# A change to a kernel

A Trainium2 kernel in raw Bass. Each change is traced through the code before it is run; then its result is given, and at the end why.

## The inputs

From the reference program:

~~~python
kernel_name = 'mk_adaln_attn_ffn_d2_seqx_r4_9a46e1'
~~~

The reference program's inputs, by name, type and shape:

~~~text
x: float32 [8, 512, 256]
cond_512: float32 [8, 128]
itok_BxS_0_999: int32 [8, 512]
itok_BxS_0_4: int32 [8, 512]
cond_64: float32 [8, 64]
fside_Bx32_0: float32 [8, 32]
mask_BxS_ik0: int32 [8, 512]
L0_cond_k_aff_w: float32 [256, 128]
L0_cond_k_aff_b: float32 [256]
L0_cond_k_w: float32 [256, 256]
L0_cond_k_b: float32 [256]
L0_cond_o_aff_w: float32 [256, 128]
L0_cond_o_aff_b: float32 [256]
L0_cond_o_w: float32 [256, 256]
L0_cond_o_b: float32 [256]
L0_attn_w_qkv: float32 [768, 256]
L0_attn_b_qkv: float32 [768]
L0_attn_w1_write: float32 [64, 256]
L0_attn_w2_write: float32 [64, 256]
L0_attn_w1_read: float32 [64, 256]
L0_attn_w2_read: float32 [64, 256]
L0_attn_w_out: float32 [256, 256]
L0_attn_b_out: float32 [256]
L0_attn_decay_logits: float32 [16]
L0_attn_bias_scale: float32 [16]
L0_cond2_pw_g: float32 [250, 256]
L0_cond2_pw_b: float32 [250, 256]
L0_cond2_cp_g: float32 [5, 256]
L0_cond2_cp_b: float32 [5, 256]
L0_cond2_tm_g: float32 [5, 256]
L0_cond2_tm_b: float32 [5, 256]
L0_cond2_ms_g: float32 [3, 256]
L0_cond2_ms_b: float32 [3, 256]
L0_cond2_mem_W1: float32 [128, 256]
L0_cond2_mem_b1: float32 [256]
L0_cond2_mem_W2: float32 [256, 256]
L0_cond2_mem_b2: float32 [256]
L0_cond2_mem_g: float32 [256]
L0_cond2_mem_be: float32 [256]
L0_cond2_noi_W1: float32 [64, 256]
L0_cond2_noi_b1: float32 [256]
L0_cond2_noi_W2: float32 [256, 256]
L0_cond2_noi_b2: float32 [256]
L0_cond2_noi_g: float32 [256]
L0_cond2_noi_be: float32 [256]
L0_cond2_res_W1: float32 [32, 256]
L0_cond2_res_b1: float32 [256]
L0_cond2_res_W2: float32 [256, 256]
L0_cond2_res_b2: float32 [256]
L0_cond2_res_g: float32 [256]
L0_cond2_res_be: float32 [256]
L0_cond2_int_W1: float32 [1536, 256]
L0_cond2_int_b1: float32 [256]
L0_cond2_int_W2: float32 [256, 256]
L0_cond2_int_b2: float32 [256]
L0_cond2_int_g: float32 [256]
L0_cond2_int_be: float32 [256]
L0_cond2_aw: float32 [6]
L0_ffn_Wr: float32 [256, 8]
L0_ffn_br: float32 [8]
L0_ffn_W1: float32 [8, 256, 1024]
L0_ffn_b1: float32 [8, 1024]
L0_ffn_W2: float32 [8, 1024, 256]
L0_ffn_b2: float32 [8, 256]
L1_cond_down_project: float32 [256, 64]
L1_cond_down_gamma: float32 [128, 64]
L1_cond_down_beta: float32 [128, 64]
L1_cond_up_project: float32 [64, 256]
L1_cond_up_gamma: float32 [128, 256]
L1_cond_up_beta: float32 [128, 256]
L1_attn_Wq: float32 [256, 256]
L1_attn_bq: float32 [256]
L1_attn_Wk: float32 [256, 256]
L1_attn_bk: float32 [256]
L1_attn_Wv: float32 [256, 256]
L1_attn_bv: float32 [256]
L1_attn_Wo: float32 [256, 256]
L1_attn_bo: float32 [256]
L1_attn_orf: float32 [64, 16]
L1_cond2_W_dec: float32 [128, 7710]
L1_cond2_b_dec: float32 [7710]
L1_cond2_V: float32 [30, 256]
L1_ffn_weight_q: int8 [256, 256]
L1_ffn_weight_scale: float32 [256]
L1_ffn_bias: float32 [256]
~~~

## The kernel

This version passes the check below. Parts that the changes do not touch are left out, as marked.

~~~python
from contextlib import ExitStack
import numpy as np
import concourse.bass as bass
from concourse import mybir
F32 = mybir.dt.float32
BF16 = mybir.dt.bfloat16
I32 = mybir.dt.int32
I8 = mybir.dt.int8
U32 = mybir.dt.uint32
ALU = mybir.AluOpType
ACT = mybir.ActivationFunctionType
X = mybir.AxisListType.X
P = 128
B, S, D = 8, 512, 256
T = S // P
K2 = D // P
H, DH = 16, 16
HG = 4
# ... lines 19 to 23 left out
M = 64
# ... lines 25 to 28 left out
NOFF = 6
# ... lines 30 to 40 left out
def offsets(fields):
    out, at = {}, 0
    for name, n in fields:
        out[name] = (at, at + n)
        at += n
    return out, at
def spread(ap, at, n, step=0):
    dims = [list(d) for d in ap.ap]
    dims.insert(at, [step, n])
    return bass.AP(ap.tensor, ap.offset, dims)
def program(nc, a, out, scratch_kind="Internal", parts="ABC"):
# ... lines 52 to 62 left out
    with top:
        def sb_in(ctx, name, shape, dt=F32):
            return ctx.enter_context(nc.sbuf_tensor(name, shape, dt))
        bank = [top.enter_context(nc.psum_tensor(f"bank{i}", [P, 512], F32)) for i in range(8)]
# ... lines 67 to 69 left out
        class Sems:
            def __init__(self, ctx, prefix):
                self.ctx, self.prefix, self.by = ctx, prefix, {}
            def __call__(self, name):
                if name not in self.by:
                    self.by[name] = self.ctx.enter_context(nc.semaphore(f"{self.prefix}_{name}"))
# ... lines 76 to 88 left out
        if True:
            l0 = ExitStack()
            with l0:
# ... lines 92 to 94 left out
                wvl = sb("wvl", [P, K2, 2 * D])
# ... lines 96 to 116 left out
                with st:
# ... lines 118 to 163 left out
                    with sctx:
                        s = Sems(sctx, "s0")
                        with nc.Block() as block:
                            @block.sync
                            def _(sp):
                                for dst, name in ((cond, "cond"), (affw, "affw"), (affb, "affb"), (kow, "kow"),
                                                  (dlr, "dlr"), (cst, "cst"), (ident, "ident")):
                                    sp.dma_start(dst[:], a[name]).then_inc(s("load1"), 16)
                                sp.dma_start(rows[:], spread(a["rows0"], 0, P)).then_inc(s("load1"), 16)
                                for dst, name in ((posd, "posd"), (low, "low"), (w1all, "w1all"), (m1, "m1"), (m2, "m2"),
                                                  (ib1, "ib1"), (wqk, "wqk")):
                                    sp.dma_start(dst[:], a[name]).then_inc(s("load2"), 16)
                                sp.dma_start(mrow[:], spread(a["mrow"], 0, B)).then_inc(s("load2"), 16)
                                for dst, name in ((dgu, "dgu"), (wdc, "wdc"), (bdc, "bdc"), (bdl, "bdl"), (vv, "vv")):
                                    sp.dma_start(dst[:], a[name]).then_inc(s("load3"), 16)
                                for dst, name in ((wvl, "wvl"), (wout, "wout"), (wint2, "wint2"), (wr, "wr"),
                                                  (obcol, "obcol"), (sel, "sel"), (tri, "tri"), (negb, "negb"), (identb, "identb"), (bvcol, "bvcol")):
                                    sp.dma_start(dst[:], a[name]).then_inc(s("load4"), 16)
# ... lines 182 to 290 left out
                            def _(act):
# ... lines 292 to 307 left out
                                for v in range(3):
                                    last = act.activation(fack[:, :, v], lnd[:, H:H + HG], ACT.Exp, scale=float(P * v))
                                last.then_inc(s("pow_ok"), 1)
# ... lines 311 to 316 left out
                                for g in range(NG):
                                    act.wait_ge(s("ut_mm"), g + 1)
                                    act.copy(ut[:, g, :], bank[UT_BANK[g]][0:KR, :]).then_inc(s("ut_ok"), 1)
# ... lines 320 to 322 left out
                            def _(dve):
# ... lines 324 to 340 left out
                                for w in range(2):
                                    last = dve.tensor_tensor(style2[:, w], sty[:, w], sty[:, w], ALU.mult)
                                last.then_inc(s("sq_ok"), 1)
# ... lines 344 to 356 left out
                                for at, j in ((2, 5), (4, 1), (6, 0)):
                                    done(dve.tensor_scalar(wint[:, at:at + K2, :], w1all[:, K2 * j:K2 * j + K2, :],
# ... lines 359 to 376 left out
                                for j in range(3):
                                    last = dve.tensor_tensor(g1[:, j, :], bank[3 + j][0:B, 0:D], mrow[:, j, 0, :], ALU.add)
                                last.then_inc(s("g1_pre"), 1)
# ... lines 380 to 394 left out
                                for j in range(3):
                                    last = dve.bn_aggr(mmv[:, j, 0:2], mstat[:, j, :])
                                last.then_inc(s("mvar"), 1)
# ... lines 398 to 444 left out
                pts = kx[:].rearrange("p t f -> p (t f)")[:, 0:T * D].rearrange("p (t f) -> p t f", t=T)
                vp = sb("vp", [P, T, H // 2, 3 * DH])
                v_of = lambda t, c: vp[:, t, :, 2 * DH * c:2 * DH * c + DH]
# ... lines 448 to 450 left out
                NPR = 4
# ... lines 452 to 457 left out
                def blocks(g, at, n):
                    ap = kk[:, g, at * P:(at + 1) * P]
                    return ap if n == 1 else bass.AP(ap.tensor, ap.offset, [list(ap.ap[0]), [(T + 1) * P, n], list(ap.ap[-1])])
                tiles_of = lambda src, n: src[:, 0:P] if n == 1 else src[:, 0:n * P].rearrange("p (n k) -> p n k", k=P)
# ... lines 462 to 471 left out
                pc3 = sb("pc3", [P, 8])
                gac = sb("gac", [P, T, 2 * D])
                gb = sb("gb", [P, T, 4 * D])
                gbf = gb[:].rearrange("p t f -> p (t f)")
                aT3 = gbf[:, 0:K2 * S].rearrange("p (m s) -> p m s", m=K2)
                rT = gbf[0:H // 2, 2 * K2 * S:2 * K2 * S + S]
                hT = gbf[:, K2 * S:2 * K2 * S].rearrange("p (m s) -> p m s", m=K2)
                cat = sb("cat", [P, 8, S])
                aT2 = cat[:].rearrange("p n s -> p (n s)")[:, T * SLOTS:T * SLOTS + K2 * S].rearrange("p (m s) -> p m s", m=K2)
                nA = sb("nA", [P, T, D])
                xN = nA
                nB = sb("nB", [P, T, D])
                stat = sb("stat", [P, T, 6])
                mv = sb("mv", [P, T, 4])
                pe8 = sb("pe8", [P, 8, T, E])
                picks = sb("picks", [P, T, E], BF16)
                sm = sb("sm", [P, 16, T])
                gi = sb("gi", [P, 4, T])
                sx = sb("sx", [P, 3, 2, T])
                sidx = sb("sidx", [P, 2, T], I32)
# ... lines 492 to 498 stand in the diff
                JOBS = [(e, lo, hi) for lo, hi in ((0, 3), (3, ST)) for e in range(E)]
                JT = [hi - lo for _, lo, hi in JOBS]
                tiles_upto = lambda k: sum(JT[0:k])
                W1, W2, RT = K2 * HID, KH * D, 3
                ew1 = [v.rearrange("p (m h) -> p m h", m=K2) for v in (big[:, 0:W1], kkf[:, 0:W1])]
                ew2 = [v.rearrange("p (m f) -> p m f", m=KH) for v in (big[:, W1:W1 + W2], kkf[:, W1:W1 + W2])]
                eb1 = [big[:, W1 + W2 + KH * n:W1 + W2 + KH * n + KH] for n in range(2)]
                eb2 = [exf[:, RT * D:RT * D + D], abf[:, 0:D]]
                er = [v.rearrange("p (t f) -> p t f", f=D) for v in (exf[:, 0:RT * D], abf[:, D:D + RT * D])]
                at = W1 + W2
                hid = kkf[:, at:at + KH * RT * P].rearrange("p (m r) -> p m r", m=KH)
                at += KH * RT * P
                yy = [kkf[:, at + n * RT * D:at + (n + 1) * RT * D].rearrange("p (t f) -> p t f", f=D) for n in range(2)]
                at = D + RT * D
                eb = [abf[:, at + n * K2 * RT * P:at + (n + 1) * K2 * RT * P].rearrange("p (m r) -> p m r", m=K2) for n in range(2)]
                buf_e = buf_d[0:E * ROWS].rearrange("(e t p) d -> e p t d", p=P, t=ST)
                y_e = y_d.rearrange("(e t p) d -> e p t d", p=P, t=ST)
                def expert_first(e, lo, hi, n):
                    return ((er[n][:, 0:hi - lo], buf_e[e][:, lo:hi]), (eb1[n], a["eb1"][e]), (ew1[n], a["eW1"][e]))
                def expert_second(e, n):
                    return ((ew2[n], a["eW2"][e]), (eb2[n], spread(a["eb2"][e, :], 0, P)))
                def iteration(b1, b2, b3):
                    lctx = ExitStack()
                    with lctx:
# ... lines 523 to 537 left out
                        with nc.Block() as block:
                            @block.sync
                            def _(sp):
# ... lines 541 to 548 left out
                                def expert_loads():
                                    def store(k):
                                        e, lo, hi = JOBS[k]
                                        sp.wait_ge(s("e_y_ok"), tiles_upto(k + 1))
                                        sp.dma_start(y_e[e][:, lo:hi], yy[k % 2][:, 0:hi - lo]).then_inc(s(f"e_out{k % 2}"), 16)
                                    for k in range(1, len(JOBS)):
# ... lines 555 to 559 left out
                                        for dst, src in expert_first(*JOBS[k], n):
                                            sp.dma_start(dst, src).then_inc(s(f"e_w1_in{n}"), 16)
                                        if k >= 2:
                                            sp.wait_ge(s("e_y_ok"), tiles_upto(k - 1))
                                        for dst, src in expert_second(JOBS[k][0], n):
                                            sp.dma_start(dst, src).then_inc(s(f"e_w2_in{n}"), 16)
# ... lines 566 to 578 left out
                                if b1 is None and b2 is not None:
                                    for dst, src in expert_first(*JOBS[0], 0) + expert_second(JOBS[0][0], 0):
                                        sp.dma_start(dst, src).then_inc(s("e_pre"), 16)
# ... lines 582 to 594 left out
                            def _(pool):
                                def gather(src, dst, k):
                                    for t in range(T):
                                        if k:
                                            pool.wait_ge(s(f"gath{t}"), 16 * k)
                                        pool.indirect_dma_start(
                                            out=dst[:, t, :], out_offset=None, in_=src,
                                            in_offset=bass.IndirectOffsetOnAxis(ap=ids[:, k * T + t:k * T + t + 1].bitcast(U32), axis=0))\
                                            .then_inc(s(f"gath{t}"), 16)
                                if b2 is not None:
                                    pool.memset(cT[:, :, 0:1], 0.0).then_inc(s("c0_ok"), 1)
                                    for t in range(T):
                                        last = pool.memset(vp[:, t, :, DH:2 * DH], 0.0)
                                    last.then_inc(s("gap_ok"), 1)
# ... lines 609 to 613 left out
                                def products(t):
                                    for n, (lo, hi) in enumerate(PARTS):
                                        if t:
                                            pool.wait_ge(s("sc_low"), 2 * (t - 1) + n + 1)
                                        pool.tensor_tensor(prod[:, lo:hi], spread(kx[:, t, 0:D], 1, hi - lo),
                                                           spread(kx[:, t, DH * lo:DH * lo + D], 1, hi - lo, DH), ALU.mult)\
# ... lines 620 to 645 left out
                                if b1 is not None:
# ... lines 647 to 652 left out
                                    for d in range(1, 8):
                                        last = pool.tensor_copy(sc[:, :, H - d, 0:H], sc[:, :, d, H - d:2 * H - d])
                                    last.then_inc(s("sc_full"), 1)
                                    pool.wait_ge(s("ex_ok"), 1)
                                    for t in range(T):
                                        for c in range(2):
                                            if t:
                                                pool.wait_ge(s("pv_used"), 4 * (t - 1) + 2 * (c + 1))
                                            kv = kx[:, t, c * P:c * P + P].rearrange("p (h d) -> p h d", d=DH)
                                            pool.tensor_tensor(pv[:, c * P:(c + 1) * P, :].rearrange("p (h d) o -> p o h d", d=DH),
                                                               spread(ex[:, t, :, 8 * c:8 * c + 8], 3, DH), spread(kv, 1, H, DH), ALU.mult)\
# ... lines 664 to 667 left out
                                if b3 is not None:
                                    pool.wait_ge(s("sidx_ok"), 1)
                                    for k in range(2):
                                        for t in range(T):
                                            pool.indirect_dma_start(
                                                out=buf_d, out_offset=bass.IndirectOffsetOnAxis(ap=sidx[:, k, t:t + 1].bitcast(U32), axis=0),
# ... lines 674 to 681 left out
                            def _(pe):
# ... lines 683 to 710 left out
                                def router_stream():
                                    srcs = ((x1, None, "x"), (gb[:, :, 2 * D:3 * D], "tt_ok", "t"), (nB, "h_ok", "h"),
                                            (gac[:, :, 0:D], "ss_ok", "s"))
                                    for n, (src, ready, at) in enumerate(srcs):
                                        yield AT[at]
# ... lines 716 to 720 left out
                                        for m in range(K2):
                                            for t in range(T):
                                                mm = pe.transpose(bank[SIDE[m]][:, t * P:(t + 1) * P], src[:, t, m * P:(m + 1) * P], ident[:])
# ... lines 724 to 806 left out
                                    first(1, *range(KH))
                                    turned(2)
                                    yield 28
                                    second(1, 0)
                                    yield 33
                                    second(1, 1, 2)
                                    first(2, 0, 1)
                                    yield 43
                                    first(2, 2)
                                    yield 47
                                    first(2, *range(3, KH))
                                    turned(3)
                                    yield 55
                                    second(2, 0, 1, 2)
                                    for k in range(3, len(JOBS)):
                                        first(k, *range(KH))
                                        if k + 1 < len(JOBS):
                                            turned(k + 1)
                                        second(k, *range(JT[k]))
                                now = lambda m, t: cT[:, m, 1 + t * P:1 + (t + 1) * P]
                                before = lambda m, t: cT[:, m, t * P:(t + 1) * P]
# ... lines 828 to 847 stand in the diff
                                        for side in range(2):
                                            n = 2 * g + side
                                            if g >= 2:
                                                pe.wait_ge(s(f"qkT_ok{g % 2}"), side + 1)
                                            for t in range(T):
                                                src = qk[:, t, side, HG * g:HG * g + HG, :].rearrange("p h r -> p (h r)")
                                                mm = pe.transpose(bank[n % 4][:, t * P:(t + 1) * P], src, ident[:])
                                            mm.then_inc(s("qkT_mm"), 1)
                                    pe.wait_ge(s("qkT_ok0"), 4)
                                    pe.wait_ge(s("qkT_ok1"), 4)
                                    pe.wait_ge(s("gap_ok"), 1)
                                def row_of(u):
                                    return units[u][0] // HG, 32 * (units[u][0] % HG)
                                def incidence(u):
                                    i = units[u][1]
                                    g, r = row_of(u)
                                    k = long_before[u]
                                    if k >= 2:
                                        pe.wait_ge(s("inc_used"), k - 1)
                                    if k % 2:
                                        pe.wait_ge(s("inc_mm"), k)
# ... lines 869 to 902 left out
                                def values(u):
# ... lines 904 to 907 left out
                                    for j in range(i + 1):
                                        for x in range(2):
                                            p, c = units[u + x][0] // 2, units[u + x][0] % 2
                                            r = 32 * (p % HG)
                                            mm = pe.matmul(bank[5][r:r + 32, i * P:(i + 1) * P], vp[:, j, p, DH * c:DH * c + 2 * DH],
# ... lines 913 to 916 left out
                                    pe.wait_ge(s("inc_used"), H // 2 + 4 if c == 0 else H)
                                    for t in range(T):
                                        mm = pe.transpose(bank[2][0:H // 2, t * P:(t + 1) * P], rinv[:, t, 8 * c:8 * c + 8], ident[:])
                                    mm.then_inc(s("rT_mm"), 1)
                                def broadcast_sums(c):
                                    pe.wait_ge(s("rT_ok"), c + 1)
                                    pe.matmul(bank[2][:], sel[:], rT, start=True, stop=True).then_inc(s("rb_mm"), 1)
                                def unit(u):
                                    if u + 2 < N:
                                        scores(u + 2)
                                    turn(u)
                                    turn(u + 1)
                                    if u:
                                        values(u - 2)
                                    if u == N // 2 + 4:
                                        turn_sums(0)
                                    if u == N // 2 + 8:
                                        broadcast_sums(0)
                                side = started(*[g() for g, on in ((router_stream, b3), (token_stream, b1)) if on is not None])
                                if experts:
                                    side += started(expert_stream())
# ... lines 938 to 943 stand in the diff
                                    scores(0)
                                interleave(unit, side)
                                if b2 is not None:
                                    turn_sums(1)
                                    values(N - 2)
                                    broadcast_sums(1)
                                    pe.wait_ge(s("att_ok"), 2)
                                    for c in range(2):
                                        for t in (2 * c, 2 * c + 1):
                                            for m in range(K2):
                                                mm = pe.matmul(bank[c][:, (t % 2) * D:(t % 2 + 1) * D], aT2[:, m, t * P:(t + 1) * P],
                                                               wout[:, m, :], start=(m == 0), stop=(m == K2 - 1))
                                        mm.then_inc(s("out_mm"), 1)
                            @block.scalar
                            def _(act):
                                done, settle = chain_of(act, s("act_own"))
                                def token_stream():
                                    yield AT["kx"]
                                    act.wait_ge(s("kx_half"), 1)
                                    act.copy(kx[:, :, D:2 * D], kx[:, :, 0:D]).then_inc(s("kx_dup"), 1)
                                    yield AT["ex"]
                                    act.wait_ge(s("ex_in"), 1)
                                    act.activation(ex[:], ex[:], ACT.Exp, scale=0.25).then_inc(s("ex_ok"), 1)
                                    yield AT["turn1_out"]
                                    for m in range(K2):
                                        act.wait_ge(s("aT_mm"), m + 1)
                                        act.copy(aT1[:, m, :], bank[SIDE[m]][:]).then_inc(s("aT_ok"), 1)
# ... lines 971 to 977 stand in the diff
                                        act.activation(cT[:, o, 1:S + 1], bank[SIDE[o]][:], ACT.Identity,
                                                       bias=obcol[:, o:o + 1], scale=pc1[:, 4 + o:5 + o])
                                def router_stream():
                                    sd = lambda n: act.activation(mv[:, :, 2:3], mv[:, :, 1:2], ACT.Sqrt, bias=eps_ln[:, 0:1])\
                                        .then_inc(s(f"sd{n}"), 1)
                                    def out_of_bank(n):
                                        for m in range(K2):
                                            act.wait_ge(s("cat_mm"), 2 * n + m + 1)
                                            act.copy(cat[:, 2 * n + m, :], bank[SIDE[m]][:]).then_inc(s("cat_ok"), 1)
                                    yield AT["x"]
                                    act.wait_ge(s("var1"), 1)
                                    sd(1)
                                    yield AT["kxmm"]
                                    out_of_bank(0)
                                    yield AT["sd2"]
                                    act.wait_ge(s("var2"), 1)
                                    sd(2)
                                    yield AT["t_out"]
                                    out_of_bank(1)
                                    yield AT["h_out"]
# ... lines 998 to 1043 left out
                                def turned(u):
                                    n = (units[u][1] + 1) * P
                                    act.wait_ge(s("turn_mm"), u + 1)
                                    if u >= 3:
                                        act.wait_ge(s("val_mm"), (u - 3) // 2 + 1)
                                    act.copy(prT[:, u % 3, 0:n], bank[3 + u % 2][:, 0:n]).then_inc(s("prT_ok"), 1)
                                def raw_out(c):
                                    act.wait_ge(s("val_mm"), (c + 1) * N // 4)
                                    act.copy(aT2[:, c, :], bank[5][:]).then_inc(s("raw_ok"), 1)
                                def sums_out(c):
                                    act.wait_ge(s("rT_mm"), c + 1)
                                    act.copy(rT, bank[2][0:H // 2, :]).then_inc(s("rT_ok"), 1)
                                def unit(u):
                                    for x in (u, u + 1):
                                        if x + 2 < N:
                                            exps(x + 2)
                                        turned(x)
                                    if u == N // 2:
                                        raw_out(0)
                                    if u == N // 2 + 6:
                                        sums_out(0)
                                side = started(*[g() for g, on in ((router_stream, b3), (token_stream, b1)) if on is not None])
                                if experts:
# ... lines 1067 to 1083 stand in the diff
                                        act.copy(qT[:, g, :], bank[(2 * g) % 4][:]).then_inc(s("qkT_ok0"), 1)
                                        act.wait_ge(s("qkT_mm"), 2 * g + 2)
                                        src = bank[(2 * g + 1) % 4]
                                        for at, n, v in KEYS:
                                            last = act.activation(blocks(g, at, n), tiles_of(src, n), ACT.Copy, scale=fack[:, g, v:v + 1])
                                        last.then_inc(s("qkT_ok0"), 1)
                                advance(side, -1)
                                if b2 is not None:
                                    exps(0)
                                    exps(1)
                                interleave(unit, side)
                                if b2 is not None:
                                    sums_out(1)
                                    raw_out(1)
                            @block.vector
                            def _(dve):
                                done, settle = chain_of(dve, s("dve_own"))
                                def token_weights():
                                    done(dve.tensor_copy(pc1[:], pcol[:, b1, :]))
                                    settle()
                                    for m in range(K2):
# ... lines 1105 to 1109 left out
                                def token_stream():
                                    yield AT["kx"]
                                    dve.wait_ge(s("kx_mm"), 1)
                                    for c in range(2):
                                        last = dve.tensor_tensor(kx[:, 2 * c:2 * c + 2, 0:D],
                                                                 bank[SIDE[c]][:].rearrange("p (t f) -> p t f", t=2),
                                                                 spread(row("kb"), 1, 2), ALU.add)
                                    last.then_inc(s("kx_half"), 1)
                                    for t in range(T):
                                        for n, (lo, hi) in enumerate(PARTS):
                                            yield AT["sums"][2 * t + n]
                                            dve.wait_ge(s("prod_ok"), 2 * t + n + 1)
                                            dve.tensor_reduce(sc[:, t, lo:hi, 0:H], prod[:, lo:hi].rearrange("p o (h d) -> p o h d", d=DH),
# ... lines 1123 to 1129 left out
                                    for t in range(T):
                                        last = dve.tensor_tensor(ex[:, t], sc[:, t, :, 0:H], spread(mx[:, t, :], 1, H), ALU.subtract)
                                    last.then_inc(s("ex_in"), 1)
# ... lines 1133 to 1148 left out
                                    nv = nA1.rearrange("p t (h d) -> p (t h) d", d=DH)
                                    dve.tensor_tensor(nv, nv, spread(rs[:].rearrange("p t h -> p (t h)"), 2, DH), ALU.mult)\
                                        .then_inc(s("on_ok"), 1)
                                def moments(src, var):
                                    for t in range(T):
                                        done(dve.bn_stats(stat[:, t, :], src[:, t, :]))
                                    settle()
                                    for t in range(T):
                                        last = dve.bn_aggr(mv[:, t, 0:2], stat[:, t, :])
                                    last.then_inc(s(var), 1)
                                def normed(dst, src, sd, ready=None):
# ... lines 1160 to 1162 left out
                                    for t in range(T):
                                        ins = dve.tensor_scalar(dst[:, t, :], src[:, t, :], mv[:, t, 0:1], mv[:, t, 3:4],
# ... lines 1165 to 1170 left out
                                def affine(dst, src, gain, off, second, ready):
                                    done(dve.tensor_tensor(dst[:], src, gain, ALU.mult))
                                    yield second
                                    settle()
                                    dve.tensor_tensor(dst[:], dst[:], off, ALU.add).then_inc(s(ready), 1)
                                    dve.wait_ge(s(ready), 1)
                                def router_stream():
# ... lines 1178 to 1235 left out
                                    for k in range(2):
                                        yield AT["place"] + 2 * k
                                        at, keep = sm[:, 6 + k], sm[:, 8 + k]
                                        step(dve.tensor_tensor(q(7), q(6), q(1 + k), ALU.mult))
                                        step(dve.tensor_reduce(at, q(7), X, ALU.add))
                                        step(dve.tensor_scalar(keep, at, float(CAP), None, ALU.is_lt))
                                        step(dve.tensor_scalar(at, at, float(CAP - 1), None, ALU.min))
# ... lines 1243 to 1247 left out
                                        step(dve.tensor_tensor(gi[:, 2 + k], sm[:, 12], at, ALU.add))
# ... lines 1249 to 1254 left out
                                def expert_stream():
# ... lines 1256 to 1271 left out
                                                .then_inc(s("e_y_ok"), 1)
                                    yield -4
                                    rows_in(0)
                                    yield 7
                                    rows_in(1)
                                    yield 10
                                    rows_out(0, 0, 1, 2)
                                    yield 12
                                    rows_in(2)
                                    yield 30
                                    rows_out(1, 0)
                                    yield 40
                                    rows_out(1, 1)
                                    yield 43
                                    rows_out(1, 2)
                                    yield 53
                                    rows_in(3)
                                    yield 62
                                    for k in range(2, len(JOBS)):
                                        if 3 < k + 1 < len(JOBS):
                                            rows_in(k + 1)
# ... lines 1293 to 1299 stand in the diff
                                        for c, lo, n in ((0, 0, 3), (1, 3, 2), (2, 5, 1)):
                                            done(dve.tensor_tensor(dst[:, :, :, lo:lo + n], spread(u[:, :, :, c], 3, n), v[:, :, :, c + 1:4], ALU.mult))
                                    settle()
                                    done(dve.tensor_tensor(la, la, lb, ALU.subtract))
                                    settle()
                                    done(dve.tensor_tensor(lb, la, la, ALU.mult))
                                    settle()
                                    dve.tensor_reduce(ln[:], lb, X, ALU.add).then_inc(s("len2"), 1)
                                    done(dve.tensor_tensor(la, la, spread(sign[:], 1, T), ALU.mult))
                                    dve.wait_ge(s("len_ok"), 1)
                                    done(dve.tensor_scalar(ln[:], ln[:], 1e-12, None, ALU.max))
                                    settle()
                                    done(dve.reciprocal(ln[:], ln[:]))
                                    settle()
                                    done(dve.tensor_tensor(lf[:, 0], ln[:, :, 0:H], spread(facr[:], 1, T), ALU.mult))
                                    done(dve.tensor_tensor(lf[:, 1], ln[:, :, 0:H], spread(row("bs"), 1, T), ALU.mult))
                                    done(dve.tensor_tensor(lf[:, 2], ln[:, :, H:2 * H], spread(facw[:], 1, T), ALU.mult))
                                    done(dve.tensor_copy(lf[:, 3], ln[:, :, H:2 * H]))
                                    settle()
                                    for n in range(4):
                                        line, at = n // 2, DH + NOFF * (n % 2)
                                        src = la[:, :, H * line:H * line + H, :]
                                        if line:
                                            src = src[:, :, :, ::-1]
                                        dve.tensor_tensor(qk[:, :, line, :, at:at + NOFF], src, spread(lf[:, n], 3, NOFF), ALU.mult)
                                    for t in range(T):
                                        dve.wait_ge(s("qk_mm"), t + 1)
                                        last = dve.tensor_tensor(qk[:, t, :, :, 0:DH].rearrange("p s h d -> p (s h) d"),
                                                          bank[QK_BANK[t]][:].rearrange("p (s d) -> p s d", d=DH),
                                                          row("bqk").rearrange("p (s d) -> p s d", d=DH), ALU.add)
                                    last.then_inc(s("qk_ok"), 1)
                                    advance(side, AT["h1"])
                                    for g in (1, 3):
# ... lines 1333 to 1335 left out
                                        src = bank[(2 * g + 1) % 4]
                                        for at, n, v in KEYS:
                                            last = dve.tensor_scalar(blocks(g, at, n), tiles_of(src, n), fack[:, g, v:v + 1], None, ALU.mult)
                                        last.then_inc(s("qkT_ok1"), 1)
# ... lines 1340 to 1346 left out
                                def biases(u):
# ... lines 1348 to 1359 left out
                                    for x in range(2):
                                        lg, dst = bank[(u + x) % 2], pr[:, (u + x) % NPR, 0:n]
# ... lines 1362 to 1368 left out
                                        dve.tensor_tensor_reduce(dst if x else tiled(dst), lg[:, 0:n] if x else tiled(lg[:, 0:n]), add, 1.0, LARGE,
# ... lines 1370 to 1390 left out
                                if b2 is not None:
# ... lines 1392 to 1397 left out
                                    for c in range(2):
                                        dve.wait_ge(s("out_mm"), c + 1)
                                        last = dve.tensor_tensor(x1[:, 2 * c:2 * c + 2, :], bank[c][:].rearrange("p (t f) -> p t f", t=2),
                                                                 xN[:, 2 * c:2 * c + 2, :], ALU.add)
                                    last.then_inc(s("x1_ok"), 1)
# ... lines 1403 to 1415 left out
QK_OUT = (2, 3, 0, 1, 2, 3)
ST_KV, ST_KVT, ST_O, ST_OT, ST_X3, ST_X3T, ST_Y, ST_Q, ST_ACC, STAGES = range(ST_KF + 4, ST_KF + 14)
H_IN, H_DN, H_UP = ST_OT, ST_X3T, ST_Y
def layer1(nc, a, out, bank, ident, sb_in, Sems, chain_of, x1_d, gate_d, y_d, prow_d, wdec_d, PR, R1, n1):
    NP = H // 2
    l1 = ExitStack()
    with l1:
# ... lines 1423 to 1437 left out
        ones32 = sb("ones32", [P, 2 * DH])
# ... lines 1439 to 1442 left out
        for n in range(LANES):
            f = lambda name, shape, dt=F32: sb(f"{name}_{n}", shape, dt)
            v = dict(gi=f("gi1", [P, 4, T]), gidx=f("gidx", [P, 2, T], I32),
# ... lines 1446 to 1448 left out
                     k2=f("k2", [P, K2, S]), vn=f("vn1", [P, T, H, DH]), kn=f("kn", [P, T, 2, 8]), kf=f("kf", [P, T, H, M]),
                     qf=f("qf", [P, NP, S]), kv=f("kv", [P, NP, 2 * DH]), kd=f("kd", [P, NP, 2 * DH]), xb=f("xb1", [P, T, D]), x2=f("x2", [P, T, D]), yg=f("yg", [P, 2, T, D]),
# ... lines 1451 to 1475 left out
        def gather_rows(pool, v, s):
            pool.wait_ge(s("idx_ok"), 1)
            for k in range(2):
                for t in range(T):
                    pool.indirect_dma_start(out=v["yg"][:, k, t, :], out_offset=None, in_=y_d,
                                            in_offset=bass.IndirectOffsetOnAxis(ap=v["gidx"][:, k, t:t + 1].bitcast(U32), axis=0))\
# ... lines 1482 to 1496 left out
        def fetch_head(sp, v, s, b):
            for dst, src in ((v["dgb"][:].rearrange("p k h -> p (k h)"), spread(prow_d[b, PR["dg"][0]:PR["db"][1]], 0, P)),
                             (v["ugb"][:].rearrange("p k h -> p (k h)"), spread(prow_d[b, PR["ug"][0]:PR["ub"][1]], 0, M))):
                sp.dma_start(dst, src).then_inc(s("h_in"), 16)
# ... lines 1501 to 1522 left out
        def head_act(act):
            def lane(n, v, s):
                bk = v["bank"]
                yield H_IN
                for m in range(K2):
                    act.wait_ge(s("xT_mm"), m + 1)
                    act.copy(v["xT"][:, m, :], bk[m][:]).then_inc(s("xT_ok"), 1)
# ... lines 1530 to 1550 left out
        with sctx:
            s = Sems(sctx, "s1")
            lane_sems = [lambda name, n=n: s(f"{name}_{n}") for n in range(LANES)]
            with nc.Block() as block:
                @block.sync
                def _(sp):
# ... lines 1557 to 1561 left out
                    for dst, name in loads:
                        sp.dma_start(dst[:], a[name]).then_inc(s("load"), 16)
# ... lines 1564 to 1590 left out
        def body(b2, more):
            sctx = ExitStack()
            with sctx:
                s = Sems(sctx, "c")
                with nc.Block() as block:
                    @block.sync
                    def _(sp):
                        for n, v in enumerate(lane_bufs):
                            b = LANES * b2 + n
                            for dst, src in ((v["brow"][:], spread(prow_d[b, PR["bias"][0]:PR["bias"][1]], 0, P)),
                                             (v["wde"][:], wdec_d[b])):
                                sp.dma_start(dst, src).then_inc(s(f"p_in_{n}"), 16)
# ... lines 1603 to 1635 left out
                    def _(pe):
                        def lane(n, v, s):
                            bk = v["bank"]
                            def transposes(src, name, eye=ident, of=lambda b: b[:]):
                                for m in range(K2):
                                    for t in range(T):
                                        mm = pe.transpose(of(bk[2 + m])[:, t * P:(t + 1) * P], src[:, t, m * P:(m + 1) * P], eye[:])
# ... lines 1643 to 1650 left out
                            for i in range(2 + 2 * K2):
# ... lines 1652 to 1658 left out
                                mm.then_inc(s("qk_mm"), 1)
# ... lines 1660 to 1668 left out
                            mv.then_inc(s("v_mm"), 1)
                            mm.then_inc(s("kn_mm"), 1)
                            for i in range(8):
                                yield ST_KF + i // 2
                                t, m = i // 2, i % 2
                                if i == 0:
                                    pe.wait_ge(s("v_ok"), 1)
# ... lines 1676 to 1682 left out
                                dst = bk[(2, 0)[i % 2]][:]
                                pe.matmul(dst, orfq[:, i % 2, :], v["qs"][:, i // 2, :], start=True, stop=True).then_inc(s("qf_mm"), 1)
# ... lines 1685 to 1737 left out
                    def _(act):
                        def lane(n, v, s):
                            bk = v["bank"]
                            yield ST_QK
                            for i in range(2 + 2 * K2):
                                if i == 4:
                                    yield ST_QK + 1
                                if i >= 2:
                                    src = bk[QK_OUT[i]]
                                    act.wait_ge(s("qk_mm"), i + 1)
                                    for r, fn in ((0, ACT.Identity), (64, ACT.Square)):
                                        last = act.activation(v["qs"][r:r + 64, i - 2, :], src[r:r + 64, :], fn, bias=qscol[r:r + 64, i - 2:i - 1])
                                    last.then_inc(s("qsq_ok"), 1)
# ... lines 1751 to 1758 left out
                            for m in range(K2):
                                act.wait_ge(s("o_mm"), m + 1)
                                act.copy(v["onT"][:, m, :], bk[m][:]).then_inc(s("o_ok"), 1)
                            yield ST_X3T
                            for m in range(K2):
                                act.wait_ge(s("x3T_mm"), m + 1)
                                act.copy(v["x3T"][:, m, :], bk[2 + m][:]).then_inc(s("x3T_ok"), 1)
                            yield ST_Q
                            for m in range(K2):
                                act.wait_ge(s("qbT_mm"), m + 1)
                                act.copy(v["qbT"][:, m, :], bk[2 + m][:].bitcast(BF16)[:, 0:S]).then_inc(s("qbT_ok"), 1)
                        in_stages(s, lane, *([head_act(act)] if more else []))
                    @block.vector
                    def _(dve):
                        def lane(n, v, s):
# ... lines 1774 to 1779 left out
                            for i in range(2):
                                dve.wait_ge(s("qk_mm"), i + 1)
# ... lines 1782 to 1787 left out
                            dve.wait_ge(s("v_mm"), 1)
                            for c in range(2):
                                last = dve.tensor_tensor(v["vn"][:, 2 * c:2 * c + 2].rearrange("p t h d -> p (t h) d"),
                                                         bk[2 + c][:].rearrange("p (h d) -> p h d", d=DH),
                                                         spread(row("bv"), 1, 2).rearrange("p t (h d) -> p t h d", d=DH), ALU.add)
                            last.then_inc(s("v_ok"), 1)
# ... lines 1794 to 1818 left out
                            src = bk[3][:].rearrange("p (w n c) -> p w n c", w=2, c=2 * DH)
                            for h in range(2):
                                at, by = slice(h * M, h * M + M), slice(h * DH, h * DH + DH)
                                dve.tensor_copy(v["kv"][at, :, by], src[at, 0, :, by])
                                ap, sums = v["kd"][at, 0, h:h + 1], src[at, 1, :, h * DH]
                                last = dve.tensor_copy(bass.AP(ap.tensor, ap.offset, [list(ap.ap[0]), [4 * 2 * DH + 2, 2], [2 * DH, 4], [4, 8]]),
                                                       spread(sums.rearrange("p (g x) -> p g x", g=2), 3, 8))
                            last.then_inc(s("kv_ok"), 1)
# ... lines 1827 to 1837 left out
                            for c in range(2):
                                last = dve.tensor_tensor(v["x3"][:, 2 * c:2 * c + 2, :], two(bk[2 + c]), v["xb"][:, 2 * c:2 * c + 2, :], ALU.add)
                            last.then_inc(s("x3_ok"), 1)
# ... lines 1841 to 1869 left out
def layouts(i):
# ... lines 1871 to 1892 left out
    o["wvl"] = tiles(np.concatenate([wqkv[:, 2 * D:]] + [i[f"L0_attn_{k}"].T for k in
# ... lines 1894 to 1904 left out
    o["cst"] = np.stack([q, P - q, (r < DH), (r >= DH) & (r < DH + NOFF), (r >= DH + NOFF) & (r < DH + 2 * NOFF),
# ... lines 1906 to 1912 left out
    o["sel"] = np.repeat(np.eye(H // 2, dtype=f), DH, 1)
# ... lines 1914 to 1947 left out
    orf = np.zeros((8, DH, 8, M), f)
# ... lines 1949 to 1952 left out
    nk[np.arange(P), np.arange(P) // DH] = -1.0 / 8
    o["nrmk"] = nk
    nq = np.zeros((P, P), f)
    for p in range(P):
        h = p // DH % 2
# ... lines 1958 to 1964 left out
    for c in range(P):
        for g in range(2):
            s2[c // 32 * 32 + 2 * g + c // DH % 2, g, c] = 1
# ... lines 1968 to 1981 left out
~~~

## The check

Each version is built for the chip and then run in the instruction-level simulator with its race detector on. The run must end, and the outputs must be finite and agree with the reference within bounds. A version can fail by a data race, a semaphore race, a deadlock, NaN or inf, wrong values, a read of memory that it has not written, or a refusal by the build. The simulator fills memory that was never written with NaN and refuses most reads of bytes that still belong to an earlier tile. The race detector takes semaphore waits and drains, with what follows from them, as order. Queue order serves between TensorE's matmuls and transposes, except in the row-tile case below; on another engine it does not order a compute instruction's write after an earlier compute instruction's read, whatever the distance. It also counts as data races, when nothing orders them, two engines on one PSUM bank and 32-partition quadrant, reads included; two matmuls from different row tiles of one tiling mode into one bank and quadrant; and two Pool instructions in which different Q7 cores both read or both write the same 16 partitions, the cores being counted from each operand's start partition. A wait on an engine's compute instruction covers its earlier compute instructions. Most reads of SBUF or PSUM bytes last written under another tensor's name are refused, padding included.

## Change 1, to the kernel above

~~~diff
--- before.py
+++ after.py
@@ -492,7 +492,7 @@
                 units = [(2 * (2 * d + x) + c, i) for d in range(H // 4) for i in (3, 0, 2, 1) for c in range(2) for x in range(2)]
                 N = len(units)
                 long_before = [sum(i == T - 1 for _, i in units[0:u]) for u in range(N)]
-                QK_BANK = (4, 5, 0, 1)
+                QK_BANK = (4, 5, 2, 3)
                 PARTS = ((0, 5), (5, 9))
                 SIDE = (6, 7)
                 kkf, abf, exf = kk[:].rearrange("p g s -> p (g s)"), att_buf[:], ex_at[:]
@@ -828,20 +828,26 @@
                                 def project_lines():
                                     pe.wait_ge(s("c0_ok"), 1)
                                     for t in range(T):
-                                        for lo, hi, at in ((0, 448, now), (448, 512, before)):
+                                        for lo, hi, at in ((D, D + 192, now), (D + 192, 2 * D, before)):
                                             for m in range(K2):
-                                                mm = pe.matmul(bank[t][:, lo:hi], at(m, t), wvl[:, m, lo:hi],
-                                                               start=(m == 0), stop=(m == K2 - 1))
-                                        mm.then_inc(s("vl_mm"), 1)
+                                                mm = pe.matmul(bank[t // 2][:, (t % 2) * D + lo - D:(t % 2) * D + hi - D], at(m, t),
+                                                               wvl[:, m, lo:hi], start=(m == 0), stop=(m == K2 - 1))
+                                    mm.then_inc(s("line_mm"), 1)
+                                def project_values():
+                                    for t in range(T):
+                                        if t % 2 == 0:
+                                            pe.wait_ge(s("line_ok"), 3 * (t // 2 + 1))
+                                        for m in range(K2):
+                                            mm = pe.matmul(bank[t // 2][:, (t % 2) * D:(t % 2 + 1) * D], now(m, t), wvl[:, m, 0:D],
+                                                           start=(m == 0), stop=(m == K2 - 1))
+                                        mm.then_inc(s("v_mm"), 1)
                                 def project():
                                     for t in range(T):
-                                        if t >= 2:
-                                            pe.wait_ge(s("vl_ok"), t - 1)
                                         for m in range(K2):
                                             mm = pe.matmul(bank[QK_BANK[t]][:], now(m, t), wqk[:, m, :], start=(m == 0), stop=(m == K2 - 1))
                                         mm.then_inc(s("qk_mm"), 1)
                                 def turn_features():
-                                    pe.wait_ge(s("vl_ok"), T)
+                                    pe.wait_ge(s("v_ok"), T)
                                     pe.wait_ge(s("qk_ok"), 1)
                                     pe.wait_ge(s("pad_ok"), 1)
                                     for g in range(HG):
@@ -938,6 +944,7 @@
                                 if b2 is not None:
                                     project_lines()
                                     project()
+                                    project_values()
                                 advance(side, AT["kxmm"])
                                 if b2 is not None:
                                     turn_features()
@@ -971,7 +978,7 @@
                                     yield AT["c_out"]
                                     act.wait_ge(s("wk_ok"), 1)
                                     if b2 is not None:
-                                        act.wait_ge(s("qk_mm"), T)
+                                        act.wait_ge(s("v_mm"), T)
                                     for o in range(K2):
                                         yield AT["c_out"] + 2 * o
                                         act.wait_ge(s("c_mm"), o + 1)
@@ -1067,17 +1074,19 @@
                                     side += started(expert_stream())
                                 advance(side, AT["x"])
                                 if b2 is not None:
-                                    for t in range(T):
-                                        act.wait_ge(s("vl_mm"), t + 1)
-                                        bl = bank[t]
-                                        act.copy(bass.AP(vp, v_of(t, 0).offset, [list(v_of(t, 0).ap[0]), [3 * DH, H // 2], [2 * DH, 2], [1, DH]]),
-                                                 bl[:, 0:D].rearrange("p (n c d) -> p n c d", c=2, d=DH))
-                                        for dst, src in ((0, D), (64, D + 192), (128, D + 64)):
+                                    act.wait_ge(s("line_mm"), 1)
+                                    for c in range(2):
+                                        both = bank[c][:].rearrange("p (t f) -> p t f", t=2)
+                                        for dst, src in ((0, 0), (64, 192), (128, 64)):
                                             n = 128 if dst == 128 else 64
-                                            last = act.copy(pts[:, t, dst:dst + n], bl[:, src:src + n])
-                                        last.then_inc(s("vl_ok"), 1)
+                                            act.copy(pts[:, 2 * c:2 * c + 2, dst:dst + n], both[:, :, src:src + n]).then_inc(s("line_ok"), 1)
                                     act.wait_ge(s("len2"), 1)
                                     act.activation(ln[:], ln[:], ACT.Sqrt).then_inc(s("len_ok"), 1)
+                                    for t in range(T):
+                                        act.wait_ge(s("v_mm"), 2 * (t // 2) + 2)
+                                        act.copy(bass.AP(vp, v_of(t, 0).offset, [list(v_of(t, 0).ap[0]), [3 * DH, H // 2], [2 * DH, 2], [1, DH]]),
+                                                 bank[t // 2][:, (t % 2) * D:(t % 2 + 1) * D].rearrange("p (n c d) -> p n c d", c=2, d=DH))\
+                                            .then_inc(s("v_ok"), 1)
                                     advance(side, AT["kxmm"])
                                     for g in (0, 2):
                                         act.wait_ge(s("qkT_mm"), 2 * g + 1)
@@ -1293,7 +1302,7 @@
                                         rows_out(k, *range(JT[k]))
                                 def features():
                                     advance(side, AT["z"])
-                                    dve.wait_ge(s("vl_ok"), T)
+                                    dve.wait_ge(s("line_ok"), 6)
                                     pa = pts[:, :, 0:P].rearrange("p t (s c) -> p t s c", c=4)
                                     pb = pts[:, :, P:2 * P].rearrange("p t (s c) -> p t s c", c=4)
                                     for dst, u, v in ((la, pa, pb), (lb, pb, pa)):
~~~

### Trace

1. Hunks in order.
 - `QK_BANK` goes from (4, 5, 0, 1) to (4, 5, 2, 3).
 - `project_lines` writes only `wvl` columns D..2D, into banks 0 and 1, two tiles per bank, with one `line_mm`. `project_values` is new: `wvl` columns 0..D into banks 0 and 1, waits on `line_ok`, increments `v_mm`. `project` loses its `vl_ok` waits. `turn_features` waits `v_ok`.
 - PE calls `project_values()` after `project()`.
 - ACT at `c_out` waits `v_mm` T instead of `qk_mm` T.
 - ACT copies the lines in six copies (`line_ok`), does the Sqrt, then four value copies (`v_ok`).
 - DVE `features` waits `line_ok` 6.

2. Line matmul indices. D = 256. The two ranges are (256, 448, now) and (448, 512, before), the old boundary split at 448. Output columns are `(t % 2) * D + lo - D`. For t=0: bank 0, 0:192 and 192:256. For t=1: bank 0, 256:448 and 448:512. For t=3: bank 1, 256:448 and 448:512. Widths match `wvl[:, m, lo:hi]` (192 and 64). All fit in 512 fp32, one bank.

3. Does a later `start=True` in the same bank spoil an earlier partial sum? The Trainium skill's PSUM page says `first_mm` clears the written bits of the whole bank over the quadrants, not the data. Each group here runs m=0 then m=1 and closes before the next group starts, and matmuls complete in program order. For t=0, columns 0:192 are finished when 192:256 clears the bits. The same holds in `project_values`: t=0 finishes both m before t=1 starts. No group is left open.

4. Line copies. `both` is bank c viewed as [P, 2, 256]. Pairs (dst, src) are (0,0), (64,192), (128,64); the old sources were D, D+192, D+64, so each is the old one less D. Sizes are 64, 64, 128: sources 0:64, 192:256, 64:192, destinations 0:64, 64:128, 128:256. The output `pts[:, 2c:2c+2, dst:dst+n]` is [P,2,n], as is the input. c=0 gives tiles 0,1 and c=1 gives tiles 2,3, matching `bank[t // 2]`. ACT may read PSUM and write SBUF in fp32. Every byte of `pts` for four tiles is written.

5. Are those reads ordered after the matmuls? `line_mm` is on the final matmul (t=3, m=1, 448:512), and ACT waits for 1. PE completes in order, so banks 0 and 1 are both finished. PE next writes banks 4, 5, 2, 3 in `project`, so ACT reading 0 and 1 meets no PE write.

6. Reuse of banks 0 and 1 by values. `line_ok` rises 1, 2, 3 for bank 0 and 4, 5, 6 for bank 1, all from ACT, a strict FIFO. PE waits 3 at t=0 and 6 at t=2; t=1 uses bank 0, already covered. While PE writes bank 0 at t=0, ACT may be reading bank 1: different banks.

7. Value copies. PE increments `v_mm` at each t. ACT waits 2·(t//2)+2: 2, 2, 4, 4. So bank 0 is read only after t=0 and t=1, although each t is a separate increment; a wait of t+1 would have let ACT read bank 0 during the t=1 matmul. Bank 1 is read only after t=3. During ACT's reads of bank 0, the value matmuls write bank 1 only. After t=3 PE reaches `turn_features`, which waits `v_ok` T = 4, the number of increments made. Source columns `(t % 2) * D` match the matmul's, and the `vp` destination pattern is the old one.

8. Banks 2 and 3 for QK. Is there an older reader? In the printed path, only the old lines stage used them before `project` in this block; the side streams print `bank[SIDE[m]]`, 6 and 7. The expert bank lines are left out and unchanged. DVE reads `bank[QK_BANK[t]]` after `qk_mm` t+1, through the same table. Each t has its own bank, so PE at t=3 does not collide with DVE on earlier tiles. This also explains why the removed `vl_ok` wait in `project` is not needed: it protected banks 0 and 1 only.

9. First transposes into `bank[n % 4]`: n=0,1 hit banks 0,1, whose ACT readers are covered by `v_ok` 4. n=2,3 hit banks 2,3, whose DVE readers are covered by `qk_ok` 1, on the last of the four adds. From n=4 the waits on `qkT_ok` are unchanged. Banks 4 and 5 in `turned` and `values` come after `qk_ok` too.

10. `cT`. `project_values` reads `now(m, t)` later than `project` did, so a wait on `qk_mm` T alone does not cover those reads. The printed writer, ACT at `c_out`, now waits `v_mm` T, which covers the last reads by lines, QK and values. The pool memset of column 0 comes before all of this through `c0_ok`.

11. `vp` and `pts` readers. `vp` is read by PE in `values(u)`, after `turn_features` waited `v_ok` 4 and `gap_ok`. `pts` is read by DVE after `line_ok` 6, all line copies. `pts` lies in `kx`; ACT's line writes finish before DVE passes that wait, and the later `kx` writes by DVE come behind the `settle()` that follows its products of `pts` in `features`, with ACT's duplicate behind `kx_half`. That part is not changed.

12. Is there a cycle? PE: lines, `project` (no wait), values (needs `line_ok` 3 and 6). ACT: `advance(side, AT["x"])`, lines (needs `line_mm`), then `len2`, Sqrt, then `v_mm`. DVE: `advance(side, AT["z"])`, `line_ok` 6, then `len2`, then `len_ok`. ACT gives all six `line_ok` before it waits for `len2`, so PE gets through values without DVE's `len2`. PE's `kxmm` side step follows values, so a DVE side step needing `kx_mm` can still be met. ACT's Sqrt stands where it did relative to its side streams. PE's `turn_features` needs `v_ok` 4, which needs `len2` and `v_mm`; `len2` needs no transposed features. Could `c_out` run before the value copies? Both ACT `advance` calls around this code bracket it: a `c_out` at or before `AT["x"]` would have waited `qk_mm` T while old `project` waited `vl_ok` from later ACT code, a cycle in the passing code. So it lies later, when `v_mm` 4 is reachable.

13. Leftover names. `vl_mm` and `vl_ok` no longer have increments. Every printed wait on them is replaced: `project`, `turn_features`, ACT lines, `features`. Left-out iteration lines could hold another wait or reuse a new name such as `v_ok`; nothing printed shows either. The `v_mm` and `v_ok` of `layer1` are in other `Sems` objects. The semaphore count grows by two, and no buffer is added.

14. Weighing. No fault is found in indices, bank ownership, written bits, counts or wait cycles. The riskiest new access is the value matmul back into banks 0 and 1 after the lines, closed by `pe.wait_ge(s("line_ok"), 3 * (t // 2 + 1))`; its paired ACT read is closed by `2 * (t // 2) + 2`, and the longer life of `cT` by the moved `v_mm` wait. The forecast is a pass, with the remaining doubt in left-out lines.

Verdict before the run: it passes the check (chance of passing: 91 in 100).

### Result

The version passed the check.

## Why change 1 passed

A near version failed with a data race:

~~~text
PsumBankConflict: PSUM bank conflict (core 0): Activation READ(bank0) and the earlier PE WRITE(bank0) both use PSUM bank 0, partitions 0-31, and nothing orders them: the earlier instruction is PE instruction #189 and engine Activation is only synchronized with PE instructions through #187.
Prior Instruction I-780 :  PE Matmult out=[dt.float32@bank0_set+256:[[512, 128], [1, 256]]] in=[dt.float32@wvl_set+512:[[1024, 128], [1, 256]], dt.float32@cT_set+642:[[1026, 128], [1, 128]]] start_tensor_calc=False stop_tensor_calc=True tile_size=(128, 128) tile_position=(0, 0)  update:S[a_v_mm]++1
[cut]
~~~

From that version to this one:

~~~diff
--- before.py
+++ after.py
@@ -1084,5 +1084,5 @@
                                     act.activation(ln[:], ln[:], ACT.Sqrt).then_inc(s("len_ok"), 1)
                                     for t in range(T):
-                                        act.wait_ge(s("v_mm"), t + 1)
+                                        act.wait_ge(s("v_mm"), 2 * (t // 2) + 2)
                                         act.copy(bass.AP(vp, v_of(t, 0).offset, [list(v_of(t, 0).ap[0]), [3 * DH, H // 2], [2 * DH, 2], [1, DH]]),
                                                  bank[t // 2][:, (t % 2) * D:(t % 2 + 1) * D].rearrange("p (n c d) -> p n c d", c=2, d=DH))\
~~~

The riskiest place is the value stage. `project_values` puts two tiles in one bank, `bank[t // 2]`, but increments `v_mm` after each tile. A count of 1 therefore says only that the left half of bank 0 is done; the matmuls for t=1 still write columns 256:512 of that bank.

The near version waited `t + 1`. At t=0 ACT could start reading bank 0 after `v_mm` 1. The message shows this: the Activation READ of bank0 was synchronized with PE only through #187, while PE #189, writing `bank0_set+256` and incrementing `a_v_mm`, was unordered. That offset is the t=1 half. The columns are disjoint, but the bank and partitions 0-31 are shared.

Here the wait is `2 * (t // 2) + 2`, giving 2, 2, 4, 4, so each bank is read only when both its tiles are complete. In the other direction, `pe.wait_ge(s("line_ok"), 3 * (t // 2 + 1))` holds PE at 3 for bank 0 and 6 for bank 1 until the line copies have left it.

The deciding rule is ordering by bank and 32-partition quadrant, not by address. The message applies it, and the Trainium skill's PSUM page states it for two engines, with different columns still colliding on the chip.

The trace in hindsight. The forecast was right. Step 7 decided it: it computed 2, 2, 4, 4 and named `t + 1` as the wait that would let ACT read bank 0 during the t=1 matmul, which is the near version's failure. Step 6 closed the opposite direction with 3 and 6. Step 13's doubt about another wait on `vl_mm` or `vl_ok` in left-out lines is settled by the run ending without deadlock. Step 8 rested on left-out lines for the expert stream's banks, and step 12 inferred the place of `c_out` from the passing code; the clean run bears both out in the simulator.

To carry over. When two tiles are packed into one PSUM bank but the producer still increments once per tile, check that the other engine's first read of the bank waits for the count of the bank's last tile, even if the columns are disjoint.
